# Gated cross-attention layer followed by a top-two routed expert layer

A Trainium2 kernel in raw Bass, and a series of changes to it. Each change is traced through the code, then its result is given.

The kernel handles B sequences one after another: Pool and the DVE normalise, TensorE projects and computes scores and outputs in PSUM, ScalarE takes exponentials and writes the high part of each probability, and the DVE and Pool compute the low part. With S = 1024 the sizes are T = 8, HT = 4, KT = NT = 9, H = 4, NI = 36 and SC = 64. While sequence b is in its front and attention, the second norm, router and scatter of sequence b - 1 run between its steps, and the norm of sequence b + 1 is prepared. Each engine runs its own instruction stream, and hand-written counting semaphores such as `y_ready`, `rstd2_ready`, `exp_done` and `p_ready_pool` order the sharing of buffers, also within one engine. A second phase then runs the experts on the scattered rows.

## The inputs

The reference program's inputs, by name, type and shape:

~~~text
x: float32 [4, 1024, 256]
ctx_768: float32 [4, 64, 192]
mask_BxS2_bk0: bool [4, 64]
g_xattn: float32 [1]
g_ffn: float32 [1]
L0_xattn_ln_x_g: float32 [192]
L0_xattn_ln_x_b: float32 [192]
L0_xattn_ln_l_g: float32 [256]
L0_xattn_ln_l_b: float32 [256]
L0_xattn_qn_g: float32 [64]
L0_xattn_kn_g: float32 [64]
L0_xattn_Wq: float32 [256, 256]
L0_xattn_Wkv: float32 [512, 192]
L0_xattn_Wlkv: float32 [512, 256]
L0_xattn_Wo: float32 [256, 256]
L0_xattn_bo: float32 [256]
L0_ffn_w_router: float32 [256, 8]
L0_ffn_w1: float32 [8, 256, 1024]
L0_ffn_b1: float32 [8, 1024]
L0_ffn_w2: float32 [8, 1024, 256]
L0_ffn_b2: float32 [8, 256]
~~~

## The kernel

This version passes the check below. Parts that the changes do not touch are left out, as marked.

~~~python
from contextlib import ExitStack
import concourse.bass as bass
from concourse import mybir
F32 = mybir.dt.float32
F32R = mybir.dt.float32r
BF16 = mybir.dt.bfloat16
I32 = mybir.dt.int32
U8 = mybir.dt.uint8
ALU = mybir.AluOpType
ACT = mybir.ActivationFunctionType
AX = mybir.AxisListType.X
P = 128
def flamingo_gated_layer(nc, x, ctx_768, mask, g_xattn, g_ffn, ln_x_g, ln_x_b, ln_l_g, ln_l_b, qn_g, kn_g,
                         Wq, Wkv, Wlkv, Wo, bo, w_router, w1, b1, w2, b2, out):
    B, S, D = x.shape
    _, SC, DC = ctx_768.shape
    DH = qn_g.shape[0]
    H = Wq.shape[0] // DH
    NE = w_router.shape[1]
    HID = w1.shape[2]
    T = S // P
    NT = T + 1
    EC = D // P
    QK = 2 * H * DH
    HALF = S // 2
    HT = T // 2
    GROUPS_W = 6
    LATENT_GROUPS = 2 * EC
    GROUPS = LATENT_GROUPS + 2
    KT = NT
    NI = H * KT
    BLOCK = 32
    OUT_SLOTS = 3
    NP_RING = 3
    POOL_LO = (16, 18, 25, 27)
    ROWS_AT = 4
    AHEAD = 2
    EPS, RMS_EPS = 1e-5, 1e-8
    SCALE = float(DH) ** -0.5
    SAFE = 60.0
    TM = 256
    MH = TM // P
    NTOK = B * S
    REGION = NTOK + TM
    ROW = D + 2
    HC = HID // P
    NTILES = 2 * NTOK // TM + NE - 1
    routed = nc.dram_tensor("routed", (NE * REGION, ROW), F32).ap()
    total = nc.dram_tensor("total", (NTOK + TM, D), F32).ap()
    persistent = ExitStack()
    with persistent, nc.allow_non_contiguous_dma(reason="columns of parameters, a few bytes each"):
        pad_rows = persistent.enter_context(nc.sbuf_tensor("pad_rows", [P, MH, ROW], F32))
        pad_at = persistent.enter_context(nc.sbuf_tensor("pad_at", [P, NE], I32))
        tile_count = persistent.enter_context(nc.sbuf_tensor("tile_count", [P, 1], I32))
        tile_row = persistent.enter_context(nc.sbuf_tensor("tile_row", [P, NTILES], I32))
        tile_switch = persistent.enter_context(nc.sbuf_tensor("tile_switch", [P, NTILES], I32))
        b1_raw = persistent.enter_context(nc.sbuf_tensor("b1_raw", [P, HC], F32))
        b2_raw = persistent.enter_context(nc.sbuf_tensor("b2_raw", [P, D], F32))
        ident = persistent.enter_context(nc.sbuf_tensor("ident", [P, P], F32))
        lnf = persistent.enter_context(nc.sbuf_tensor("lnf", [P, 2, HALF], F32))
        xr = persistent.enter_context(nc.sbuf_tensor("xr", [P, T, D], F32))
        xn = persistent.enter_context(nc.sbuf_tensor("xn", [P, T, D], F32))
        Q1 = persistent.enter_context(nc.sbuf_tensor("Q1", [P, H, S], F32R))
        K1 = persistent.enter_context(nc.sbuf_tensor("K1", [P, H, S + P], F32R))
        flat = lambda a: a[:].rearrange("p a b -> p (a b)")
        xrow = flat(lnf)[:, 0:MH * ROW].rearrange("p (m r) -> p m r", m=MH)
        x_loaded = persistent.enter_context(nc.semaphore("x_loaded"))
# ... lines 68 to 73 left out
        with ExitStack() as ctx:
            def sb(name, shape, dt=F32):
                return ctx.enter_context(nc.sbuf_tensor(name, shape, dt))
            def sem(name):
                return ctx.enter_context(nc.semaphore(name))
# ... lines 79 to 177 left out
            psS = [ctx.enter_context(nc.psum_tensor(f"psS{i}", [P, S], F32)) for i in range(2)]
            psO = [ctx.enter_context(nc.psum_tensor(f"psO{i}", [P, S], F32)) for i in range(2)]
# ... lines 180 to 217 left out
            den_step = sem("den_step")
            den_ready = sem("den_ready")
            o_read = sem("o_read")
            att_hi_ready = sem("att_hi_ready")
            att_ready = sem("att_ready")
            o_done = sem("o_done")
            x2_ready = sem("x2_ready")
            x2_stored = sem("x2_stored")
            st2_ready = sem("st2_ready")
            mv2_ready = sem("mv2_ready")
            var2_ready = sem("var2_ready")
            rstd2_ready = sem("rstd2_ready")
            y_ready = [sem("y_ready"), sem("y_ready_pool")]
            y2_ready = sem("y2_ready")
            yT_done = sem("yT_done")
            yT_ready = sem("yT_ready")
            logits_done = sem("logits_done")
            route = sem("route")
            ez_ready = sem("ez_ready")
            chosen_ready = sem("chosen_ready")
            rank_done = sem("rank_done")
            base_ready = sem("base_ready")
            plan_ready = sem("plan_ready")
            slots_ready = sem("slots_ready")
            scattered = sem("scattered")
# ... lines 243 to 249 left out
            pads_filled = sem("pads_filled")
            passed = sem("passed")
            NCONST = 16
            NPOOL = 17
            ROUTE = 21
            block = ctx.enter_context(nc.Block())
            def load_sequence(sp, b):
                sp.dma_start(xr[:], x[bass.ds(b, 1)].rearrange("a (t p) d -> p (a t) d", p=P)).then_inc(seq_loaded, 16)
                sp.dma_start(cr[:], ctx_768[bass.ds(b, 1)].rearrange("a s d -> (a s) d")).then_inc(seq_loaded, 16)
                sp.dma_start(mask_u8[:], mask[bass.ds(b, 1)].rearrange("a s -> s a")).then_inc(seq_loaded, 16)
            def store_tokens(sp, b):
                sp.wait_ge(x2_ready, b * T + T)
                sp.dma_start(total[bass.ds(b * S, S)].rearrange("(t p) d -> p t d", p=P), xb[:]).then_inc(x2_stored, 16)
            def value_slots(V, t, p):
                return V[0:p, t, :].rearrange("p (i s d) -> p i s d", i=H // 2, s=3)[:, :, 0:3:2, :]
            def halves(odd):
                return (slice(DH, P), slice(0, DH)) if odd else (slice(0, DH), slice(DH, P))
            def turned_heads(t, keep):
                ps, n = psS[t % 2], P if t < T else SC
                pairs = lambda c: ps[keep, c:c + H // 2 * n].rearrange("p (h n) -> p h n", h=H // 2)
                return pairs(0), pairs(H // 2 * P), slice(t * P, t * P + n)
            def wait_probabilities(eng, b, i):
                before = sum(k < i for k in POOL_LO)
                if i in POOL_LO:
                    eng.wait_ge(p_ready_pool, b * len(POOL_LO) + (before + 1))
                else:
                    eng.wait_ge(p_ready, b * (NI - len(POOL_LO)) + (i - before + 1))
            def probabilities_lo(eng, b, i):
                p = P if i % KT < T else SC
                eng.wait_ge(exp_done, b * NI + (i + 1))
                hi = p_hi[i % NP_RING]
                lo = p_lo[i % NP_RING] if i % KT < T else hi[SC:2 * SC, :]
                return eng.tensor_tensor(lo[0:p, :], p_f32[i % 2][0:p, :], hi[0:p, :].bitcast(F32), ALU.subtract)
            def normed_row(eng, b, t):
                if t % HT == 0:
                    eng.wait_ge(rstd2_ready, b + 1)
                    eng.sem_inc(passed, 1)
                eng.tensor_scalar(rows[0][:, t, 0:D], xb[:, t, :], mv2[:, t, 0:1], rstd2[:, t:t + 1], ALU.subtract,
                                  ALU.mult).then_inc(y_ready[t // HT], 1)
            def norm_group(g):
                if g >= LATENT_GROUPS:
                    c = g - LATENT_GROUPS
                    return lnf[:, g % 2, 0:SC], lc_hi[:, c, 0:SC], lc_lo[:, c, 0:SC]
                hb, c = divmod(g, EC)
                cols = slice(hb * HALF, (hb + 1) * HALF)
                return lnf[:, g % 2, :], ln_hi[:, c, cols], ln_lo[:, c, cols]
            def weight_groups():
                f = lambda o, n: o[:, n * HALF:(n + 1) * HALF]
                two = lambda a: a.rearrange("p (c n) -> p c n", c=2)
                yield f(psS[0], 0), w_hi[:, 0, 0:QK], w_lo[:, 0, 0:QK]
                yield f(psS[0], 1), w_hi[:, 1, 0:QK], w_lo[:, 1, 0:QK]
# ... lines 301 to 304 left out
            def norm_psum(g):
                if g >= LATENT_GROUPS:
                    return psS[0][:, (g - LATENT_GROUPS) * HALF:(g - LATENT_GROUPS) * HALF + SC]
                hb, c = divmod(g, EC)
                return psS[hb][:, c * HALF:(c + 1) * HALF]
            def scores_psum(i):
                return psS[(i + 1) % 2]
            def out_psum(t):
                n = t % OUT_SLOTS
                return psO[n // 2][:, (n % 2) * HALF:(n % 2) * HALF + D]
            @block.sync
            def _(sp):
# ... lines 317 to 342 left out
                with sp.Fori(0, B - 1) as b:
                    sp.wait_ge(xn_ready, b * 3 + 3)
                    sp.sem_inc(passed, 1)
                    sp.wait_ge(xb_ready, b + 1)
                    sp.wait_ge(mask_ready, b + 1)
# ... lines 348 to 368 left out
            def _(pool):
# ... lines 370 to 384 left out
                def norm_root(b):
                    pool.wait_ge(var_ready, b + 1)
                    pool.tensor_tensor(rstd[:], var_in[:], minus_half[:, 0:NT], ALU.pow).then_inc(rstd_ready, 1)
                def second_root(b):
                    pool.wait_ge(var2_ready, b + 1)
                    pool.tensor_tensor(rstd2[:], var2[:], minus_half[:, 0:T], ALU.pow).then_inc(rstd2_ready, 1)
                def head_roots(b, with_rows):
                    for t in range(NT):
                        n = 8 if t < T else H
                        p = P if t < T else SC
                        pool.wait_ge(ssm_ready, b * NT + (t + 1))
                        pool.tensor_tensor(rr[0:p, t % 2, 0:n], ssm[0:p, t % 2, 0:n], minus_half[0:p, 0:n],
                                           ALU.pow).then_inc(rr_ready, 1)
                        if with_rows and t == 1:
                            second_root(b - 1)
                        if with_rows and 2 <= t < 2 + T - HT:
                            normed_row(pool, b - 1, HT + t - 2)
                def residual(b):
                    pool.tensor_tensor(xb[:], xr[:], tbo[:].unsqueeze(1).to_broadcast([P, T, D]),
                                       ALU.add).then_inc(xb_ready, 1)
                def scatter(b):
                    pool.wait_ge(slots_ready, b + 1)
                    pool.wait_ge(y2_ready, b + 1)
                    pool.sem_inc(passed, 1)
                    for t in range(T):
                        for k in range(2):
                            pool.indirect_dma_start(routed, bass.IndirectOffsetOnAxis(ap=slot_i[:, k, t:t + 1], axis=0),
                                                    rows[k][:, t, :], None,
                                                    bounds_check=NE * REGION - 1).then_inc(scattered, 16)
                def second_rows(b):
                    for half in y_ready:
                        pool.wait_ge(half, b * HT + HT)
                        pool.sem_inc(passed, 1)
                    pool.tensor_copy(rows[1][:, :, 0:D], rows[0][:, :, 0:D]).then_inc(y2_ready, 1)
                def cut_probabilities(b, steps):
                    for i in steps:
                        probabilities_lo(pool, b, i).then_inc(p_ready_pool, 1)
                norm_root(0)
                head_roots(0, False)
                pool.wait_ge(dve_const, 5)
                pool.wait_ge(seq_loaded, 48)
                residual(0)
                cut_probabilities(0, POOL_LO[0:2])
                norm_root(1)
                cut_probabilities(0, POOL_LO[2:])
                with pool.Fori(1, B) as b:
                    head_roots(b, True)
                    pool.wait_ge(x2_stored, b * 16)
                    for half in y_ready:
                        pool.wait_ge(half, b * HT)
                        pool.sem_inc(passed, 1)
                    residual(b)
                    second_rows(b - 1)
                    scatter(b - 1)
                    cut_probabilities(b, POOL_LO[0:2])
                    with pool.If(b < B - 1):
                        norm_root(b + 1)
                    cut_probabilities(b, POOL_LO[2:])
                    pool.wait_ge(scattered, b * (32 * T))
                    pool.sem_inc(passed, 1)
                second_root(B - 1)
                scatter(B - 1)
                pool.wait_ge(scattered, B * (32 * T))
            @block.scalar
            def _(act):
# ... lines 450 to 454 left out
                def front(b, with_router):
                    def norm_hi(g):
# ... lines 457 to 462 left out
                        act.activation(dst, norm_psum(g), ACT.Identity, scale=gain[:, c:c + 1], bias=bias[:, c:c + 1])
                        if with_router and g in (0, EC):
                            act.wait_ge(o_done, b * T - (HT if g == 0 else 0))
                        act.activation(hi, norm_psum(g), ACT.Identity, scale=gain[:, c:c + 1],
                                       bias=bias[:, c:c + 1]).then_inc(ln_hi_ready, 1)
# ... lines 468 to 507 left out
                            heads_hi(t - 2)
                    if with_router:
                        turned_rows(b - 1)
                def turned_rows(b):
                    for hb in range(2):
                        act.wait_ge(yT_done, b * 2 + (hb + 1))
                        act.activation(yT[:, :, hb * HALF:(hb + 1) * HALF],
                                       psO[1 - hb][:].rearrange("p (c n) -> p c n", c=EC), ACT.Copy).then_inc(yT_ready, 1)
                def router_exp(b):
                    act.wait_ge(route, b * ROUTE + 3)
                    act.activation(pe_[:], lz[:], ACT.Exp).then_inc(ez_ready, 1)
                def second_rows(b):
                    for half in y_ready:
                        act.wait_ge(half, b * HT + HT)
                    act.activation(rows[1][:, :, 0:D], rows[0][:, :, 0:D], ACT.Copy).then_inc(y2_ready, 1)
                def attention(b, with_router):
                    def attention_hi(c, n):
                        act.wait_ge(o_read, b * 2 * H + (4 * c + 3 + n))
                        cols = slice(n * HALF, (n + 1) * HALF)
                        act.activation(att_hi[:, c, cols], attf[:, c, cols], ACT.Copy).then_inc(att_hi_ready, 1)
                    act.wait_ge(mask_ready, b + 1)
                    for i in range(NI):
                        h, kt = divmod(i, KT)
                        p = P if kt < T else SC
                        bias = shift[:, 0:1] if kt < T else mask_bias[:, 0:1]
                        act.wait_ge(s_done, b * NI + (i + 1))
                        if i >= NP_RING:
                            act.wait_ge(av_done, b * NI + (i - NP_RING + 1))
                        act.activation(p_hi[i % NP_RING][0:p, :], scores_psum(i)[0:p, :], ACT.Exp, bias=bias).then_inc(p_hi_done, 1)
                        if i >= 2:
                            wait_probabilities(act, b, i - 2)
                        act.activation(p_f32[i % 2][0:p, :], scores_psum(i)[0:p, :], ACT.Exp, bias=bias).then_inc(exp_done, 1)
                        if with_router and i == 1:
                            router_exp(b - 1)
                        if i in (24, 25):
                            attention_hi(0, i - 24)
                    for n in range(2):
                        attention_hi(1, n)
# ... lines 546 to 557 left out
            def _(dve):
                def norm_stats(b, part):
                    if part == 0:
                        dve.wait_ge(seq_loaded, b * 48 + 48)
                        dve.bn_stats(stats[0:SC, T, :], cr[:])
                    for t in range(part * HT, part * HT + HT):
                        dve.bn_stats(stats[:, t, :], xr[:, t, :]).then_inc(stat_ready, 1)
                def norm_variance(b):
                    dve.wait_ge(stat_ready, b * T + T)
                    dve.sem_inc(passed, 1)
                    for t in range(T):
                        dve.bn_aggr(mv[:, t, :], stats[:, t, :])
                    dve.bn_aggr(mv[0:SC, T, :], stats[0:SC, T, :]).then_inc(mv_ready, 1)
                    dve.wait_ge(mv_ready, b + 1)
                    dve.tensor_scalar(var_in[:, 0:T], mv[:, 0:T, 1], 1.0 + EPS, EPS * EPS, ALU.mult, ALU.add)
                    dve.tensor_scalar(var_in[0:SC, T:NT], mv[0:SC, T, 1:2], EPS, None, ALU.add).then_inc(var_ready, 1)
                def norm_rows(b, part):
                    if part == 0:
                        dve.wait_ge(rstd_ready, b + 1)
                        dve.tensor_scalar(cn[:, 0:DC], cr[:], mv[0:SC, T, 0:1], rstd[0:SC, T:NT], ALU.subtract,
                                          ALU.mult).then_inc(xn_ready, 1)
                    for t in range(part * HT, part * HT + HT):
                        ins = dve.tensor_scalar(xn[:, t, :], xr[:, t, :], mv[:, t, 0:1], rstd[:, t:t + 1], ALU.subtract, ALU.mult)
                    ins.then_inc(xn_ready, 1)
                NORM_STEPS = (16, 18, 19, 25, 27)
                def norm_part(b, n):
                    if n < 2:
                        norm_stats(b, n)
                    elif n == 2:
                        norm_variance(b)
                    else:
                        norm_rows(b, n - 3)
                def mask_to_bias(b, first=False):
                    if not first:
                        dve.wait_ge(exp_done, b * NI)
                        dve.sem_inc(passed, 1)
                    dve.tensor_scalar(mask_bias[:], mask_u8[:], 3e38, -3e38, ALU.mult, ALU.add).then_inc(mask_cut, 1)
                    dve.wait_ge(mask_cut, b + 1)
                    dve.tensor_tensor(mask_bias[:], mask_bias[:], shift[0:SC, :], ALU.min).then_inc(mask_ready, 1)
                def norm_lo(b, g):
                    dve.wait_ge(ln_hi_ready, b * GROUPS + (g + 1))
                    src, hi, lo = norm_group(g)
                    dve.tensor_tensor(lo, src, hi.bitcast(F32), ALU.subtract).then_inc(ln_ready, 1)
                def front(b, with_last):
                    def mean_squares(t):
                        p, n = (P, 8) if t < T else (SC, H)
                        dve.wait_ge(proj_read, b * NT + (t + 1))
                        if t >= 2:
                            dve.wait_ge(rr_ready, b * NT + (t - 1))
                        dve.tensor_reduce(ss[0:p, t % 2, 0:n], sq[0:p, t % 2, 0:n * DH].rearrange("p (h d) -> p h d", d=DH),
                                          AX, ALU.add).then_inc(ss_ready, 1)
                        dve.wait_ge(ss_ready, b * NT + (t + 1))
                        dve.tensor_scalar(ssm[0:p, t % 2, 0:n], ss[0:p, t % 2, 0:n], 1.0 / DH, RMS_EPS * RMS_EPS, ALU.mult,
                                          ALU.max).then_inc(ssm_ready, 1)
                        v0 = QK if t < T else H * DH
                        dve.tensor_tensor(value_slots(V_lo, t, p),
                                          psO[t % 2][0:p, v0:v0 + H * DH].rearrange("p (i s d) -> p i s d", i=H // 2, s=2),
                                          value_slots(V_hi, t, p).bitcast(F32), ALU.subtract).then_inc(v_ready, 1)
                    def scale_heads(t):
# ... lines 617 to 620 left out
                        ins = dve.tensor_tensor(
                            qkd[0:p, t % 2, 0:n * DH].rearrange("p (h d) -> p h d", d=DH),
                            qk_sb[0:p, t % 3, 0:n * DH].rearrange("p (h d) -> p h d", d=DH),
                            rr[0:p, t % 2, 0:n].unsqueeze(2).to_broadcast([p, n, DH]), ALU.mult)
                        ins.then_inc(qkd_ready, 1)
                    def heads_lo(t):
                        dve.wait_ge(qk_hi_ready, b * NT + (t + 1))
                        for odd in range(2):
                            keep, other = halves(odd)
                            q_src, k_src, cols = turned_heads(t, keep)
                            if t < T:
                                dve.scalar_tensor_tensor(
                                    out=Q1[other, odd:H:2, cols], in0=q_src, scalar=gqk[keep, 0:1],
                                    in1=Q1[keep, odd:H:2, cols].bitcast(F32), op0=ALU.mult, op1=ALU.subtract)
                            ins = dve.tensor_tensor(K2[keep, :, cols], k_src, K1[keep, odd:H:2, cols].bitcast(F32), ALU.subtract)
                        ins.then_inc(qk_ready, 1)
                    for t in range(NT + 2):
                        if with_last and t < 2:
                            for u in range(t * HT, t * HT + HT):
                                second_stats(b - 1, u)
                        if with_last and t == 1:
                            second_variance(b - 1)
                        if t == 2:
                            for g in range(LATENT_GROUPS, GROUPS):
                                norm_lo(b, g)
                        if with_last and ROWS_AT <= t < ROWS_AT + HT:
                            normed_row(dve, b - 1, t - ROWS_AT)
                        if t < NT:
                            mean_squares(t)
                        if 1 <= t <= NT:
                            scale_heads(t - 1)
                        if t >= 2:
                            heads_lo(t - 2)
                def attention(b, between):
                    def denominators(h, n):
                        v0 = 0 if h % 2 == 0 else DH
                        d0 = DH - v0
                        cols = slice(n * HALF, (n + 1) * HALF)
                        dve.wait_ge(av_done, b * NI + KT * (h + 1))
                        if h > 0:
                            dve.wait_ge(o_read, b * 2 * H + (2 * h + n - 1))
                        dve.transpose(den[d0:d0 + DH, cols], psO[h % 2][d0:d0 + DH, cols]).then_inc(den_step, 1)
                        dve.wait_ge(den_step, b * 4 * H + (4 * h + 2 * n + 1))
                        dve.reciprocal(den_inv[v0:v0 + DH, :], den[d0:d0 + DH, n * HALF:(n + 1) * HALF:BLOCK]).then_inc(den_step, 1)
                    def quotients(h, n):
                        v0 = 0 if h % 2 == 0 else DH
                        cols = slice(n * HALF, (n + 1) * HALF)
                        dve.wait_ge(den_step, b * 4 * H + (4 * h + 2 * n + 2))
                        dve.transpose(den[v0:v0 + DH, cols].rearrange("p (k j) -> p k j", j=BLOCK),
                                      den_inv[v0:v0 + DH, :].unsqueeze(2).to_broadcast([DH, HALF // BLOCK, BLOCK])).then_inc(den_ready, 1)
                        dve.wait_ge(den_ready, b * 2 * H + (2 * h + n + 1))
                        dve.tensor_tensor(attf[v0:v0 + DH, h // 2, cols], psO[h % 2][v0:v0 + DH, cols], den[v0:v0 + DH, cols],
                                          ALU.mult).then_inc(o_read, 1)
                    def attention_lo(c, n):
                        cols = slice(n * HALF, (n + 1) * HALF)
                        dve.wait_ge(att_hi_ready, b * 2 * EC + (2 * c + n + 1))
                        dve.tensor_tensor(att_lo[:, c, cols], attf[:, c, cols], att_hi[:, c, cols].bitcast(F32),
                                          ALU.subtract).then_inc(att_ready, 1)
                    for i in range(NI):
                        if i not in POOL_LO:
                            probabilities_lo(dve, b, i).then_inc(p_ready, 1)
                        h, kt = divmod(i, KT)
                        if h >= 1 and kt in (2, 4):
                            denominators(h - 1, kt // 2 - 1)
                        if h >= 1 and kt in (3, 5):
                            quotients(h - 1, kt // 2 - 1)
                        if i in (26, 28):
                            attention_lo(0, (i - 26) // 2)
                        between(i)
                    denominators(H - 1, 0)
                    quotients(H - 1, 0)
                    denominators(H - 1, 1)
                    attention_lo(H // 2 - 1, 0)
                    quotients(H - 1, 1)
                    attention_lo(H // 2 - 1, 1)
                def residual(b, t):
                    if t == 0:
                        dve.wait_ge(xb_ready, b + 1)
                    dve.wait_ge(o_done, b * T + (t + 1))
                    dve.scalar_tensor_tensor(out=xb[:, t, :], in0=out_psum(t), scalar=gate[:, 0:1], in1=xb[:, t, :],
                                             op0=ALU.mult, op1=ALU.add).then_inc(x2_ready, 1)
                def second_stats(b, t):
                    dve.wait_ge(x2_ready, b * T + (t + 1))
                    dve.bn_stats(st2[:, t, :], xb[:, t, :]).then_inc(st2_ready, 1)
                def second_variance(b):
                    dve.wait_ge(st2_ready, b * T + T)
                    dve.sem_inc(passed, 1)
                    for t in range(T):
                        ins = dve.bn_aggr(mv2[:, t, :], st2[:, t, :])
# ... lines 710 to 716 left out
                    def then_step(ins):
                        step[0] += 1
                        ins.then_inc(route, 1)
                        dve.wait_ge(route, b * ROUTE + step[0])
# ... lines 721 to 727 left out
                def router_softmax(b):
# ... lines 729 to 731 left out
                    then_step(dve.reciprocal(psum_[:], psum_[:]))
                    then_step(dve.tensor_tensor(prob[:], pe_[:], wide(psum_[:]), ALU.mult))
                def router_largest(b, k):
                    then_step = stepper(b, 6 + 6 * k)
# ... lines 736 to 784 left out
                dve.tensor_copy(tile_id[:], tile_i[:])
                dve.tensor_scalar(region0[:], iota_i[:, 0:8], float(REGION), None, ALU.mult).then_inc(dve_const, 1)
                for g, (src, hi, lo) in enumerate(weight_groups()):
                    dve.wait_ge(w_hi_ready, g + 1)
# ... lines 789 to 791 left out
                dve.wait_ge(consts_loaded, 16 * NCONST)
                dve.tensor_tensor(qg_row[:], qg_row[:], kg_row[:], ALU.mult).then_inc(dve_const, 1)
                dve.scalar_tensor_tensor(out=gqk[:], in0=qg[:], scalar=SCALE, in1=kg[:], op0=ALU.mult,
                                         op1=ALU.mult).then_inc(dve_const, 1)
                dve.wait_ge(dve_const, 2)
                dve.tensor_reduce(shift[:], qg_row[:], AX, ALU.max, apply_absolute_value=True).then_inc(dve_const, 1)
                dve.wait_ge(gate_ready, 1)
                dve.tensor_scalar(tbo[:], bo_row[:], gate[:, 0:1], None, ALU.mult).then_inc(dve_const, 1)
                dve.wait_ge(dve_const, 4)
                dve.tensor_scalar(shift[:], shift[:], -SCALE * DH, SAFE, ALU.mult, ALU.add).then_inc(dve_const, 1)
                dve.wait_ge(dve_const, 6)
                dve.tensor_scalar(shift[:], shift[:], 0.0, None, ALU.min).then_inc(dve_const, 1)
# ... lines 804 to 812 left out
                def next_norm(i):
                    if i in NORM_STEPS:
                        norm_part(1, NORM_STEPS.index(i))
# ... lines 816 to 848 left out
                def then_plan(ins):
                    plan_step[0] += 1
                    ins.then_inc(plan_ready, 1)
                    dve.wait_ge(plan_ready, plan_step[0])
# ... lines 853 to 874 left out
                then_plan(dve.scalar_tensor_tensor(out=tile_switch[:], in0=expert_f[:], scalar=1.0, in1=last_f[:], op0=ALU.add,
                                                   op1=ALU.mult))
                for k, (raw, hi, lo) in enumerate(w1_parts + w2_parts):
                    dve.wait_ge(first_hi_ready, k + 1)
                    dve.tensor_tensor(lo, raw, hi.bitcast(F32), ALU.subtract).then_inc(first_cut, 1)
            @block.tensor
            def _(pe):
# ... lines 882 to 895 left out
                def passes(o, parts):
                    for n, (l, r) in enumerate(parts):
                        ins = pe.matmul(o, l, r, start=(n == 0), stop=(n == len(parts) - 1))
                    return ins
                def turn_latents(b, first=False):
                    if not first:
                        pe.wait_ge(exp_done, b * NI)
                        pe.sem_inc(passed, 1)
                    for hb in range(2):
                        pe.wait_ge(xn_ready, b * 3 + (hb + 2))
                        for c in range(EC):
                            for t in range(HT):
                                ins = pe.transpose(psS[hb][:, c * HALF + t * P:c * HALF + (t + 1) * P],
                                                   xn[:, hb * HT + t, c * P:(c + 1) * P], ident[:])
                            ins.then_inc(xT_done, 1)
                def front(b, with_router):
                    def turn_context():
                        pe.wait_ge(xn_ready, b * 3 + 1)
                        pe.sem_inc(passed, 1)
                        pe.wait_ge(ln_hi_ready, b * GROUPS + EC)
                        pe.sem_inc(passed, 1)
                        for c in range(2):
                            pe.transpose(psS[0][:, c * HALF:c * HALF + SC], cn[:, c * P:(c + 1) * P], ident[0:SC, 0:SC]).then_inc(xT_done, 1)
                    def project(t):
                        if t in (0, HT, T):
                            pe.wait_ge(ln_ready, b * GROUPS + EC * (t // HT + 1))
                        if with_router and t < 2:
                            pe.wait_ge(x2_ready, b * T)
                        if t >= 2:
# ... lines 925 to 937 left out
                    def turn_heads(t):
# ... lines 939 to 943 left out
                        if t == T:
                            pe.sem_inc(passed, 1)
                        p, n = (P, H) if t < T else (SC, H // 2)
                        for j in range(n):
                            col = j * P if t < T else H // 2 * P + j * SC
                            ins = pe.transpose(psS[t % 2][:, col:col + p], qkd[0:p, t % 2, j * P:(j + 1) * P], ident[0:p, 0:p])
                        ins.then_inc(qkT_done, 1)
                    for t in range(NT + 2):
                        if t < NT:
                            project(t)
                        if t == 1:
                            turn_context()
                        if t >= 2:
                            turn_heads(t - 2)
                        if with_router and t >= NT:
                            turn_rows(b - 1, t - NT)
                def turn_rows(b, hb):
                    pe.wait_ge(y_ready[hb], b * HT + HT)
                    for c in range(EC):
                        for t in range(HT):
                            ins = pe.transpose(psO[1 - hb][:, c * HALF + t * P:c * HALF + (t + 1) * P],
                                               rows[0][:, hb * HT + t, c * P:(c + 1) * P], ident[:])
                    ins.then_inc(yT_done, 1)
                def logits(b):
                    for t in range(T):
                        if t % HT == 0:
                            pe.wait_ge(yT_ready, b * 2 + (t // HT + 1))
                        ins = passes(psO[1][:, t * NE:(t + 1) * NE], [(yT[:, c, t * P:(t + 1) * P], router[:, c, :]) for c in range(EC)])
                    ins.then_inc(logits_done, 1)
                def ranks(b):
                    pe.wait_ge(chosen_ready, b + 1)
                    pe.matmul(psO[1][:, 0:T * NE], tri[:], chosen[:], start=True, stop=True)
                    pe.matmul(psO[1][:, HALF:HALF + T * NE], ones[:], chosen[:], start=True, stop=True).then_inc(rank_done, 1)
                def attention(b, with_router):
                    def scores(i):
                        h, kt = divmod(i, KT)
                        if i < 2:
                            pe.wait_ge(qk_ready, b * NT + (T + i))
                        if i >= 2:
                            pe.wait_ge(exp_done, b * NI + (i - 1))
                        keys = slice(kt * P, (kt + 1) * P)
                        for n in range(2):
                            pe.matmul(scores_psum(i)[:, n * HALF:(n + 1) * HALF], K1[:, h, keys], Q1[:, h, n * HALF:(n + 1) * HALF],
                                      start=True, stop=False)
                        rows_hi = slice(0, DH) if h % 2 == 0 else slice(DH, P)
                        for n in range(2):
                            ins = pe.matmul(scores_psum(i)[:, n * HALF:(n + 1) * HALF], K2[rows_hi, h // 2, keys],
                                            Q1[rows_hi, h, n * HALF:(n + 1) * HALF], start=False, stop=True)
                        ins.then_inc(s_done, 1)
                    def values(i):
                        h, kt = divmod(i, KT)
                        wait_probabilities(pe, b, i)
                        if kt == 0 and h >= 2:
                            pe.wait_ge(o_read, b * 2 * H + 2 * (h - 1))
                        p = P if kt < T else SC
                        v0 = (3 * (h // 2) + h % 2) * DH
                        vh, vl = V_hi[:, kt, v0:v0 + P], V_lo[0:p, kt, v0:v0 + P]
                        ph, pl = p_hi[i % NP_RING], p_lo[i % NP_RING]
                        products = [(vh, ph), (vh, pl), (vl, ph[0:p])] if kt < T else [(vh, ph), (vl, ph[0:p])]
                        for n in range(2):
                            cols = slice(n * HALF, (n + 1) * HALF)
                            for k, (v, pr) in enumerate(products):
                                ins = pe.matmul(psO[h % 2][:, cols], v, pr[:, cols], start=(kt == 0 and k == 0),
                                                stop=(kt == KT - 1 and k == len(products) - 1))
                        ins.then_inc(av_done, 1)
                    for i in range(NI + AHEAD):
                        if i < NI:
                            scores(i)
                        if with_router and i == 1:
                            logits(b - 1)
                        if with_router and i == 8:
                            ranks(b - 1)
                        if with_router and i == KT + AHEAD:
                            pe.wait_ge(slots_ready, b)
                            pe.sem_inc(passed, 1)
                        if i >= AHEAD:
                            values(i - AHEAD)
                def project_out(b):
                    for t in range(T):
                        if t in (0, HT):
                            pe.wait_ge(att_ready, b * 2 * EC + (2 * EC - 1 + t // HT))
                        if t >= OUT_SLOTS:
                            pe.wait_ge(x2_ready, b * T + (t - OUT_SLOTS + 1))
# ... lines 1027 to 1038 left out
                project_out(B - 1)
                for hb in range(2):
                    pe.wait_ge(x2_ready, B * T)
                    turn_rows(B - 1, hb)
                logits(B - 1)
                ranks(B - 1)
# ... lines 1045 to 1047 left out
def experts_phase(nc, plan, pad_rows, ident, xrow, x_loaded, raw, cut_weights, parts, w1, b1, w2, b2, routed, total, out):
    NE, D, HID = w1.shape
    EC, HC = D // P, HID // P
    MH, ROW = pad_rows.shape[1:]
    TM = MH * P
    REGION = routed.shape[0] // NE
    NTOK = REGION - TM
    NQ = HC // 2
# ... lines 1056 to 1059 left out
    NTILES = tile_row.shape[1]
    with ExitStack() as ctx:
        def sb(name, shape, dt=F32):
            return ctx.enter_context(nc.sbuf_tensor(name, shape, dt))
        def sem(name):
            return ctx.enter_context(nc.semaphore(name))
# ... lines 1066 to 1077 left out
        psH = [ctx.enter_context(nc.psum_tensor(f"psH{i}", [P, 2 * TM], F32)) for i in range(NQ)]
        psX = ctx.enter_context(nc.psum_tensor("psX", [P, EC, TM], F32))
        psY = [ctx.enter_context(nc.psum_tensor(f"psY{i}", [P, 512], F32)) for i in range(MH)]
# ... lines 1081 to 1103 left out
        PARTS = len(w1_parts) + len(w2_parts)
        def next_expert(eng, t):
            return eng.value_load(tile_switch[0:1, bass.ds(t, 1)], min_val=0, max_val=NE - 1)
        def count_of(eng):
            return eng.value_load(tile_count[0:1, 0:1], min_val=1, max_val=NTILES)
# ... lines 1109 to 1111 left out
            def load(t):
                row = sp.value_load(tile_row[0:1, bass.ds(t, 1)], min_val=0, max_val=NE * REGION - TM)
                sp.wait_ge(xT_done, t + 1)
                sp.wait_ge(meta_taken, t + 1)
                sp.dma_start(xrow, routed[bass.ds(row, TM)].rearrange("(m p) r -> p m r", p=P)).then_inc(x_loaded, 16)
# ... lines 1117 to 1125 left out
        def _(pool):
# ... lines 1127 to 1138 left out
            with pool.Fori(0, NTILES) as t, pool.If(t < tiles):
# ... lines 1140 to 1144 left out
                with pool.Else():
                    pool.wait_ge(h_done, t * HC + HC)
                    pool.sem_inc(w1_pool_ready, 1)
                pool.wait_ge(y_ready, t + 1)
                pool.sem_inc(passed, 1)
                for m in range(MH):
# ... lines 1151 to 1167 left out
            def turned_hi(t):
                act.wait_ge(xT_done, t + 2)
                act.activation(xT_hi[:], psX[:], ACT.Copy).then_inc(xT_hi_ready, 1)
# ... lines 1171 to 1198 left out
        def _(dve):
# ... lines 1200 to 1202 left out
            def turned_lo(t):
                dve.wait_ge(xT_hi_ready, t + 1)
                dve.tensor_tensor(xT_lo[:], psX[:], xT_hi[:].bitcast(F32), ALU.subtract).then_inc(xT_ready, 1)
            def take_meta(t):
                dve.wait_ge(x_loaded, t * 16 + 16)
                dve.tensor_copy(meta_next[:], xrow[:, :, D:ROW]).then_inc(meta_taken, 1)
            def cut(parts, first, ready):
                for k, (raw, hi, lo) in enumerate(parts):
                    dve.wait_ge(w_hi_ready, first + (k + 1))
                    dve.tensor_tensor(lo, raw, hi.bitcast(F32), ALU.subtract).then_inc(ready, 1)
            def results(t):
# ... lines 1214 to 1220 left out
                for m in range(MH):
                    ins = dve.tensor_scalar(y_out[:, m, :], y1[:, m, :], meta_now[:, m, 1:2], None, ALU.mult)
                ins.then_inc(y_ready, 1)
            dve.sem_inc(w1_ready, 1)
            dve.sem_inc(w2_ready, 2)
# ... lines 1226 to 1260 left out
            def turn(t):
                pe.wait_ge(x_loaded, t * 16 + 16)
                for c in range(EC):
                    for m in range(MH):
                        ins = pe.transpose(psX[:, c, m * P:(m + 1) * P], xrow[:, m, c * P:(c + 1) * P], ident[:])
                ins.then_inc(xT_done, 1)
# ... lines 1267 to 1302 left out
_INS = ['x', 'ctx_768', 'mask_BxS2_bk0', 'g_xattn', 'g_ffn', 'L0_xattn_ln_x_g', 'L0_xattn_ln_x_b', 'L0_xattn_ln_l_g',
        'L0_xattn_ln_l_b', 'L0_xattn_qn_g', 'L0_xattn_kn_g', 'L0_xattn_Wq', 'L0_xattn_Wkv', 'L0_xattn_Wlkv', 'L0_xattn_Wo',
        'L0_xattn_bo', 'L0_ffn_w_router', 'L0_ffn_w1', 'L0_ffn_b1', 'L0_ffn_w2', 'L0_ffn_b2']
def kernel(**inputs):
# ... lines 1307 to 1311 left out
    for name in _INS:
        a = np.ascontiguousarray(inputs[name])
        arrays[f"in_{name}"] = a
        args.append(nc.dram_tensor(f"in_{name}", a.shape, mybir.dt.from_np(a.dtype), kind="ExternalInput").ap())
    shape = inputs["x"].shape
    out = nc.dram_tensor("out", shape, F32, kind="ExternalOutput").ap()
# ... lines 1318 to 1321 left out
~~~

## The check

Each version is built for the chip and then run in the instruction-level simulator with its race detector on. The run must end, and the outputs must be finite and agree with the reference within bounds. A version can fail by a data race (a PSUM bank conflict among them), a semaphore race, a deadlock, NaN or inf, wrong values, a read of memory that it has not written, or a refusal by the build. The simulator fills memory that was never written with NaN and refuses most reads of bytes that still belong to an earlier tile.

## Change 1, to the kernel above

~~~diff
--- before.py
+++ after.py
@@ -33,7 +33,6 @@
     OUT_SLOTS = 3
     NP_RING = 3
     POOL_LO = (16, 18, 25, 27)
-    ROWS_AT = 4
     AHEAD = 2
     EPS, RMS_EPS = 1e-5, 1e-8
     SCALE = float(DH) ** -0.5
@@ -227,7 +226,7 @@
             mv2_ready = sem("mv2_ready")
             var2_ready = sem("var2_ready")
             rstd2_ready = sem("rstd2_ready")
-            y_ready = [sem("y_ready"), sem("y_ready_pool")]
+            y_ready = sem("y_ready")
             y2_ready = sem("y2_ready")
             yT_done = sem("yT_done")
             yT_ready = sem("yT_ready")
@@ -285,7 +284,7 @@
                     eng.wait_ge(rstd2_ready, b + 1)
                     eng.sem_inc(passed, 1)
                 eng.tensor_scalar(rows[0][:, t, 0:D], xb[:, t, :], mv2[:, t, 0:1], rstd2[:, t:t + 1], ALU.subtract,
-                                  ALU.mult).then_inc(y_ready[t // HT], 1)
+                                  ALU.mult).then_inc(y_ready, 1)
             def norm_group(g):
                 if g >= LATENT_GROUPS:
                     c = g - LATENT_GROUPS
@@ -397,8 +396,8 @@
                                            ALU.pow).then_inc(rr_ready, 1)
                         if with_rows and t == 1:
                             second_root(b - 1)
-                        if with_rows and 2 <= t < 2 + T - HT:
-                            normed_row(pool, b - 1, HT + t - 2)
+                        if with_rows and t >= 1:
+                            normed_row(pool, b - 1, t - 1)
                 def residual(b):
                     pool.tensor_tensor(xb[:], xr[:], tbo[:].unsqueeze(1).to_broadcast([P, T, D]),
                                        ALU.add).then_inc(xb_ready, 1)
@@ -412,9 +411,8 @@
                                                     rows[k][:, t, :], None,
                                                     bounds_check=NE * REGION - 1).then_inc(scattered, 16)
                 def second_rows(b):
-                    for half in y_ready:
-                        pool.wait_ge(half, b * HT + HT)
-                        pool.sem_inc(passed, 1)
+                    pool.wait_ge(y_ready, b * T + T)
+                    pool.sem_inc(passed, 1)
                     pool.tensor_copy(rows[1][:, :, 0:D], rows[0][:, :, 0:D]).then_inc(y2_ready, 1)
                 def cut_probabilities(b, steps):
                     for i in steps:
@@ -430,9 +428,8 @@
                 with pool.Fori(1, B) as b:
                     head_roots(b, True)
                     pool.wait_ge(x2_stored, b * 16)
-                    for half in y_ready:
-                        pool.wait_ge(half, b * HT)
-                        pool.sem_inc(passed, 1)
+                    pool.wait_ge(y_ready, b * T)
+                    pool.sem_inc(passed, 1)
                     residual(b)
                     second_rows(b - 1)
                     scatter(b - 1)
@@ -517,8 +514,7 @@
                     act.wait_ge(route, b * ROUTE + 3)
                     act.activation(pe_[:], lz[:], ACT.Exp).then_inc(ez_ready, 1)
                 def second_rows(b):
-                    for half in y_ready:
-                        act.wait_ge(half, b * HT + HT)
+                    act.wait_ge(y_ready, b * T + T)
                     act.activation(rows[1][:, :, 0:D], rows[0][:, :, 0:D], ACT.Copy).then_inc(y2_ready, 1)
                 def attention(b, with_router):
                     def attention_hi(c, n):
@@ -643,8 +639,6 @@
                         if t == 2:
                             for g in range(LATENT_GROUPS, GROUPS):
                                 norm_lo(b, g)
-                        if with_last and ROWS_AT <= t < ROWS_AT + HT:
-                            normed_row(dve, b - 1, t - ROWS_AT)
                         if t < NT:
                             mean_squares(t)
                         if 1 <= t <= NT:
@@ -958,7 +952,7 @@
                         if with_router and t >= NT:
                             turn_rows(b - 1, t - NT)
                 def turn_rows(b, hb):
-                    pe.wait_ge(y_ready[hb], b * HT + HT)
+                    pe.wait_ge(y_ready, b * T + HT * (hb + 1))
                     for c in range(EC):
                         for t in range(HT):
                             ins = pe.transpose(psO[1 - hb][:, c * HALF + t * P:c * HALF + (t + 1) * P],
~~~

The change moves all the in-loop `normed_row` calls to the Pool engine, one per step of `head_roots` from `t` = 1, and merges the two `y_ready` semaphores into one counted by `T`. Two things are to be checked: whether the merged `y_ready` reaches each awaited count only after the rows it stands for are written, and whether `head_roots` and the DVE's `front` still advance without waiting on each other in a cycle.

`normed_row(pool, b - 1, t - 1)` runs at `t` = 1 to 8, so Pool writes rows 0 to 7 in rising order, each with `.then_inc(y_ready, 1)`. The Trainium skill ("GPSIMD Engine Reference") states that an instruction completes when all eight Q7 cores are done, and that a core starts the next one after its own share. Increment n therefore implies the first n rows. `b * T + HT * (hb + 1)` stands for rows 0 to 3, then 0 to 7, which are the rows `turn_rows` reads. `b * T + T` covers the copy in `second_rows`, and `pool.wait_ge(y_ready, b * T)` precedes the overwrite of `xb`.

On the DVE, `mean_squares(t)` waits for `rr_ready` of step `t - 2`, while Pool's step `t` waits for `ssm_ready` of step `t` and increments `rr_ready` before its row. `second_variance(b - 1)` is issued ahead of `mean_squares(1)`, so Pool's `second_root(b - 1)` waits for work that already lies before the `ssm_ready` it has passed. `turn_rows` stands at TensorE steps 9 and 10, behind `project(8)`. Each of these waits points to an earlier step, or from Pool to the DVE's work of the same step, so no circle closes.

Verdict: it passes the check.

Result: the version passed the check.

## Change 2, on top of change 1

~~~diff
--- before.py
+++ after.py
@@ -32,7 +32,7 @@
     BLOCK = 32
     OUT_SLOTS = 3
     NP_RING = 3
-    POOL_LO = (16, 18, 25, 27)
+    POOL_LO = (17, 19, 25, 27)
     AHEAD = 2
     EPS, RMS_EPS = 1e-5, 1e-8
     SCALE = float(DH) ** -0.5
@@ -280,7 +280,7 @@
                 lo = p_lo[i % NP_RING] if i % KT < T else hi[SC:2 * SC, :]
                 return eng.tensor_tensor(lo[0:p, :], p_f32[i % 2][0:p, :], hi[0:p, :].bitcast(F32), ALU.subtract)
             def normed_row(eng, b, t):
-                if t % HT == 0:
+                if t == 0:
                     eng.wait_ge(rstd2_ready, b + 1)
                     eng.sem_inc(passed, 1)
                 eng.tensor_scalar(rows[0][:, t, 0:D], xb[:, t, :], mv2[:, t, 0:1], rstd2[:, t:t + 1], ALU.subtract,
@@ -575,7 +575,7 @@
                     for t in range(part * HT, part * HT + HT):
                         ins = dve.tensor_scalar(xn[:, t, :], xr[:, t, :], mv[:, t, 0:1], rstd[:, t:t + 1], ALU.subtract, ALU.mult)
                     ins.then_inc(xn_ready, 1)
-                NORM_STEPS = (16, 18, 19, 25, 27)
+                NORM_STEPS = (17, 18, 19, 25, 27)
                 def norm_part(b, n):
                     if n < 2:
                         norm_stats(b, n)
~~~

The change gives probability steps 17 and 19 to the Pool engine instead of 16 and 18, starts `NORM_STEPS` at 17, and makes `normed_row` wait only at row 0. Two things are to be checked: whether Pool's step-17 result lands in the partitions of `p_hi` that `values` reads, properly ordered, and whether the row-0 wait on `rstd2_ready` covers all later rows.

Step 17 has `17 % KT` = 8 = T, so `probabilities_lo` uses 64 rows: its inputs lie on partitions 0 to 63 and its output `hi[SC:2 * SC, :]` on 64 to 127. `values(17)` reads all 128 rows through `(vh, ph)` after `p_ready_pool` reaches 1, so the result lands where it is read.

Before the loop, however, `residual(0)` stands directly ahead of this step. It writes `xb` on 128 partitions, with Q7 core 4 on 64 to 79. Step 17 moves data by 64 partitions, so core 0, reading 0 to 15, writes 64 to 79. The wait between them, `exp_done` at 18, counts exponentials, while `residual(0)` reports on `xb_ready`. The Trainium skill ("GPSIMD Engine Reference") states that consecutive Pool instructions are no barrier between cores. Two cores can then write the same sixteen partitions at once, which is unsafe even in different buffers.

At row 0, Pool waits for `rstd2_ready`, and rows 1 to 7 follow in the same stream, so that place holds. The unordered pair remains, already in the first sequence.

Verdict: it fails with a data race.

Result: the version failed with a data race.

~~~text
RaceCondition: Serialization hazard (Pool instruction with Q7 core 4 writing SBUF partitions 64-79 then Pool instruction with Q7 core 0 writing SBUF partitions 64-79): the earlier instruction is Pool instruction #39 and engine Pool is only synchronized with Pool instructions through #38 when the current instruction issues; two Q7 cores both reading, or both writing, the same 16 SBUF partitions at the same time can corrupt data and hang the Pool engine (seen on trn2 hardware). Make the Pool engine wait for the earlier instruction's completion before it issues the current one.
Earlier instruction:
I-312 :  PL TensorTensor wait:S[seq_loaded]>=48 out=[dt.float32@xb_set:[[2048, 128], [1, 2048]]] in=[dt.float32@xr_set:[[2048, 128], [1, 2048]], dt.float32@tbo_set:[[256, 128], [0, 8], [1, 256]]] op=AluOpType.add  update:S[xb_ready]++1
[cut]
~~~

## Change 3, on top of change 1

~~~diff
--- before.py
+++ after.py
@@ -280,7 +280,7 @@
                 lo = p_lo[i % NP_RING] if i % KT < T else hi[SC:2 * SC, :]
                 return eng.tensor_tensor(lo[0:p, :], p_f32[i % 2][0:p, :], hi[0:p, :].bitcast(F32), ALU.subtract)
             def normed_row(eng, b, t):
-                if t % HT == 0:
+                if t == 0:
                     eng.wait_ge(rstd2_ready, b + 1)
                     eng.sem_inc(passed, 1)
                 eng.tensor_scalar(rows[0][:, t, 0:D], xb[:, t, :], mv2[:, t, 0:1], rstd2[:, t:t + 1], ALU.subtract,
~~~

The change makes `normed_row` wait on `rstd2_ready` and increment `passed` only at row 0, no longer at row `HT` as well. Two things are to be checked: whether every engine that calls `normed_row` issues row 0 before its other rows of a sequence, and whether no wait relies on the increment of `passed` dropped at row `HT`.

`head_roots` calls `second_root(b - 1)` at `t == 1` and, from that same step on, `normed_row(pool, b - 1, t - 1)`. Rows 0 to 7 thus follow in Pool's stream at `t` = 1 to 8. Row 0 waits for `rstd2_ready` at `(b - 1) + 1` = b, the count `second_root(b - 1)` produces, and Pool issues nothing further until it is reached. One `pow` fills all eight columns of `rstd2`, so rows 1 to 7, row `HT` = 4 included, read values whose write has completed. The next `second_root` comes in the next trip or after the loop, behind `pool.wait_ge(y_ready, b * T)`, so no row still reads `rstd2` when it is overwritten. After the loop Pool has no `normed_row` call; the calls for the last sequence stand in lines left out.

`passed` is incremented by `sp`, `pool`, `dve` and `pe` alike, so its count marks no event of any one engine, and no printed line waits on it. The readers of these rows are held by another counter: `turn_rows` and both `second_rows` wait on `y_ready`, which every row still increments, eight per sequence. At row `HT` the wait and its increment vanish together, and the awaited counts stay as they were.

Verdict: it passes the check.

Result: the version passed the check.

## Change 4, on top of change 3

~~~diff
--- before.py
+++ after.py
@@ -396,8 +396,8 @@
                                            ALU.pow).then_inc(rr_ready, 1)
                         if with_rows and t == 1:
                             second_root(b - 1)
-                        if with_rows and t >= 1:
-                            normed_row(pool, b - 1, t - 1)
+                        if with_rows and 2 <= t < 2 + T - HT:
+                            normed_row(pool, b - 1, HT + t - 2)
                 def residual(b):
                     pool.tensor_tensor(xb[:], xr[:], tbo[:].unsqueeze(1).to_broadcast([P, T, D]),
                                        ALU.add).then_inc(xb_ready, 1)
~~~

The change makes `head_roots` call `normed_row` at steps 2 to `1 + T - HT` for rows `HT` onward, in place of every row from step 1. Two things are to be checked: whether all `T` rows of `rows[0]` are written per sequence so that `y_ready` reaches its awaited counts, and whether reads of `rstd2` in `normed_row` stay ordered after `second_root`.

The new condition `2 <= t < 2 + T - HT` admits `t` = 2 to 5, which gives rows 4 to 7. In the version it starts from, this Pool call carried all eight rows of each in-loop sequence, and the DVE's `front` has none. `y_ready` therefore gains 4 per sequence, while `pool.wait_ge(y_ready, b * T)` asks for 8 in the first trip. Pool would stop there for good, but that wait comes only after `head_roots` has returned.

Inside `head_roots`, `second_root(b - 1)` writes `rstd2` at `t == 1`. At `t` = 2 comes the `pow` into `rr`, then row 4, which reads `rstd2[:, t:t + 1]`. The wait on `rstd2_ready` sits under `if t == 0`, and no call in `head_roots` has row 0 now. The `pow` waits for `ssm_ready` of step 2, and `mean_squares(2)` waited for `rr_ready` of step 0, which precedes `second_root`. The Trainium skill ("GPSIMD Engine Reference") states that completion does not hold back the next Pool instruction. Row 4 thus reads `rstd2` with nothing ordering it after the write, and this is met before the short count.

Verdict: it fails with a data race.

Result: the version failed with a data race.

~~~text
RaceCondition: Single-core race (core 0)
READ(rstd2) without proper synchronization with prior op WRITE(rstd2) which is Pool instruction #47, but this READ is only synchronized with Pool instructions through #45.
Prior Instruction I-339 :  PL TensorTensor wait:S[var2_ready]>=R[Pool_Pool___fori_323_i_snap_326] out=[dt.float32@rstd2_set:[[8, 128], [1, 8]]] in=[dt.float32@var2_set:[[8, 128], [1, 8]], dt.float32@minus_half_set:[[16, 128], [1, 8]]] op=AluOpType.pow  update:S[rstd2_ready]++1
[cut]
~~~

## Change 5, on top of change 3

~~~diff
--- before.py
+++ after.py
@@ -575,7 +575,7 @@
                     for t in range(part * HT, part * HT + HT):
                         ins = dve.tensor_scalar(xn[:, t, :], xr[:, t, :], mv[:, t, 0:1], rstd[:, t:t + 1], ALU.subtract, ALU.mult)
                     ins.then_inc(xn_ready, 1)
-                NORM_STEPS = (16, 18, 19, 25, 27)
+                NORM_STEPS = (17, 18, 19, 25, 27)
                 def norm_part(b, n):
                     if n < 2:
                         norm_stats(b, n)
~~~

The change moves the first entry of `NORM_STEPS` from 16 to 17, so the DVE runs the first part of `norm_stats` one attention step later. Two things are to be checked: whether the `seq_loaded` count awaited there can be reached without DVE work after step 17, and whether `norm_variance`, `norm_root` and `norm_rows` still follow one another without a cycle with `cut_probabilities`.

`load_sequence` adds 3 × 16 = 48 to `seq_loaded`, and `norm_stats(1, 0)` asks for 96. Ahead of the next load, `sp` waits for `xn_ready`, `xb_ready` and `mask_ready` of the current sequence. At step 17 the DVE first runs `probabilities_lo`, which needs `exp_done` at 18. ScalarE passed `mask_ready` before its first exponential, and `turn_latents` passed `xn_ready` at `b * 3 + 3` before any score. `xb_ready` comes from Pool's `residual`, placed ahead of its probability steps. These waits need nothing from the DVE past step 17.

The steps 17, 18 and 19 hold the two parts of `norm_stats` and then `norm_variance`, so `stat_ready` has its 4 + 4 = 8 increments before the variance asks for them. Pool cuts steps 16 and 18, then runs `norm_root`, which waits for `var_ready` from step 19. To get there the DVE needs `exp_done` at 20, and exponential 19 waits for probability 17, which the DVE cuts itself. `norm_rows` at step 25 waits for `rstd_ready`, which Pool increments before it cuts step 25. The chain runs one way.

Verdict: it passes the check.

Result: the version passed the check.
